# A change to a kernel

A Trainium2 kernel in raw Bass. Each change is traced through the code before it is run; then its result is given, and at the end why.

## The inputs

The reference program's inputs, by name, type and shape:

~~~text
x: float32 [6250, 256]
src: int32 [200000]
dst: int32 [200000]
L0_gnn_Wq: float32 [256, 256]
L0_gnn_bq: float32 [256]
L0_gnn_Wk: float32 [256, 256]
L0_gnn_bk: float32 [256]
L0_gnn_Wv: float32 [256, 256]
L0_gnn_bv: float32 [256]
L0_gnn_Wskip: float32 [256, 256]
L0_gnn_bskip: float32 [256]
L0_gnn_Wo: float32 [256, 256]
L0_gnn_bo: float32 [256]
L0_gnn_W1: float32 [256, 1024]
L0_gnn_b1: float32 [1024]
L0_gnn_W2: float32 [1024, 256]
L0_gnn_b2: float32 [256]
L0_gnn_g1: float32 [256]
L0_gnn_be1: float32 [256]
L0_gnn_g2: float32 [256]
L0_gnn_be2: float32 [256]
~~~

## The kernel

This version passes the check below. Parts that the changes do not touch are left out, as marked.

~~~python
import numpy as np
import concourse.bass as bass
from concourse import mybir
from concourse.alu_op_type import AluOpType as ALU
from contextlib import ExitStack
F32 = mybir.dt.float32
BF16 = mybir.dt.bfloat16
I16 = mybir.dt.int16
I32 = mybir.dt.int32
ACT = mybir.ActivationFunctionType
AX = mybir.AxisListType
DVE = mybir.EngineType.DVE
PE = mybir.EngineType.PE
P = 128
N, D, E = 6250, 256, 200000
H, HD, FF = 8, 32, 1024
HC = HD + 1
KC = D // P
FC = FF // P
NT = -(-N // P)
TAIL = N - (NT - 1) * P
J = 4
GE = J * P
NG = -(-E // GE)
EP = NG * GE
NQ = NG + NT - 1
PC = -(-NQ // P)
NP = PC * P
PAD_DST = 1 << 20
BIG = 1e30
SCALE = float(1.0 / np.sqrt(HD))
NTAB = 3 * J
def at(start, count, size):
    return bass.ds(start * size, count * size)
def wait(eng, sem, n):
    if isinstance(n, int) and n <= 0:
        return
    eng.wait_ge(sem, n)
def top(ap):
    wide = ap.bitcast(BF16)
    return wide[tuple([slice(None)] * (len(wide.shape) - 1) + [slice(1, None, 2)])]
def hold(eng, sem, n, passed):
    if isinstance(n, int) and n <= 0:
        return
    eng.wait_ge(sem, n)
    eng.sem_inc(passed, 1)
def row_bcast(vec, n):
    return bass.AP(vec.tensor, 0, [[0, P], [1, n]])
def project(nc, x, w, kv_dram, Qs, ident, ident_ready):
    with ExitStack() as ctx:
        sb = lambda n, s, d=F32: ctx.enter_context(nc.sbuf_tensor(n, s, d))
        sem = lambda n: ctx.enter_context(nc.semaphore(n))
# ... lines 53 to 59 left out
        psX = ctx.enter_context(nc.psum_tensor("psX", [P, 2, 512], F32))
        psKV = ctx.enter_context(nc.psum_tensor("psKV", [P, 2, 512], F32))
        psQp = ctx.enter_context(nc.psum_tensor("psQp", [P, 2, 512], F32))
# ... lines 63 to 80 left out
            def _(sp):
                def load(t, s, n4):
                    wait(sp, xt_ps, t - 3)
                    last = isinstance(t, int) and t == NT - 1
                    rows = TAIL if last else P
                    sp.dma_start(xin[0:rows, s, :], x[bass.ds(t * P, rows), :]).then_inc(x_in[s], 16)
                tiles(sp, load)
            @block.tensor
            def _(pe):
                pe.wait_ge(ident_ready, 2)
                pe.wait_ge(w_in, 3 * 16)
                def step(t, s, n4):
                    n = (n4 // 4) * 16 + 16 if isinstance(n4, int) else n4 * 4 + 16
                    pe.wait_ge(x_in[s], n)
                    wait(pe, xt_sb, t - 1)
                    for c in range(KC):
                        last = nc.tensor.transpose(psX[:, s % 2, c * P:(c + 1) * P], xin[:, s, c * P:(c + 1) * P], ident[:])
                    last.then_inc(xt_ps, 1)
                    pe.wait_ge(xt_sb, t + 1)
                    wait(pe, q_done, t - 1)
                    for c in range(KC):
                        nc.tensor.matmul(psKV[:, s % 2, :], xT[:, s % 2, c, :], wkv[:, c, :], start=c == 0, stop=c == KC - 1)
                    for c in range(KC):
                        last = nc.tensor.matmul(psQp[:, s % 2, 0:D], xT[:, s % 2, c, :], wq[:, c, :], start=c == 0, stop=c == KC - 1)
                    last.then_inc(proj_ps, 1)
                tiles(pe, step)
            @block.scalar
            def _(act):
                act.dma_start(wkv[:, :, 0:D], w["Wk"].rearrange("(c p) n -> p c n", p=P)).then_inc(w_in, 16)
                act.dma_start(wkv[:, :, D:2 * D], w["Wv"].rearrange("(c p) n -> p c n", p=P)).then_inc(w_in, 16)
                act.dma_start(wq[:], w["Wq"].rearrange("(c p) n -> p c n", p=P)).then_inc(w_in, 16)
                act.dma_start(bkv[:, 0:D], row_bcast(w["bk"], D)).then_inc(b_in, 16)
                act.dma_start(bkv[:, D:2 * D], row_bcast(w["bv"], D)).then_inc(b_in, 16)
                act.dma_start(bq[:], row_bcast(w["bq"], D)).then_inc(b_in, 16)
                def store(t, s, n4):
                    rows = TAIL if isinstance(t, int) and t == NT - 1 else P
                    act.wait_ge(kv_sb, t + 1)
                    act.dma_start(kv_dram[bass.ds(t * P, rows), :], kvo[0:rows, s, :]).then_inc(kv_out[s], 16)
                def step(t, s, n4):
                    act.wait_ge(xt_ps, t + 1)
                    wait(act, proj_ps, t - 1)
                    nc.scalar.copy(xT[:, s % 2].rearrange("p c n -> p (c n)"), psX[:, s % 2, 0:KC * P]).then_inc(xt_sb, 1)
                    if isinstance(t, int) and t == 0:
                        return
                    store(t - 1, (s - 1) % 4, n4)
                tiles(act, step)
                store(NT - 1, (NT - 1) % 4, 0)
                for s in range(4):
                    act.wait_ge(kv_out[s], 16 * len(range(s, NT, 4)))
            @block.vector
            def _(dve):
                dve.wait_ge(b_in, 3 * 16)
                def step(t, s, n4):
                    dve.wait_ge(proj_ps, t + 1)
                    if isinstance(n4, int):
                        if n4:
                            dve.wait_ge(kv_out[s], (n4 // 4) * 16)
                    else:
                        dve.wait_ge(kv_out[s], n4 * 4)
                    nc.vector.tensor_tensor(kvo[:, s, :], psKV[:, s % 2, :], bkv[:], ALU.add).then_inc(kv_sb, 1)
                    nc.vector.tensor_tensor(Qs[:, bass.ds(t, 1), :].rearrange("p a n -> p (a n)"), psQp[:, s % 2, 0:D], bq[:],
                                            ALU.add).then_inc(q_done, 1)
                tiles(dve, step)
def plan(nc, src, dst, srcp, dstp, tq_dram, TAB, IDX, trow, ident, pair_no):
    with ExitStack() as ctx:
        sb = lambda n, s, d=F32: ctx.enter_context(nc.sbuf_tensor(n, s, d))
        sem = lambda n: ctx.enter_context(nc.semaphore(n))
# ... lines 148 to 167 left out
        psB = ctx.enter_context(nc.psum_tensor("psB", [P, 2, 512], F32))
        psT = ctx.enter_context(nc.psum_tensor("psT", [P, 4, 512], F32))
# ... lines 170 to 182 left out
        with nc.Block() as block:
            @block.sync
            def _(sp):
                sp.dma_start(srcp[0:E].rearrange("(a b) -> a b", a=16), src.rearrange("(a b) -> a b", a=16)).then_inc(padded, 16)
                sp.dma_start(dstp[0:E].rearrange("(a b) -> a b", a=16), dst.rearrange("(a b) -> a b", a=16)).then_inc(padded, 16)
                sp.wait_ge(pad_set, 2)
                sp.dma_start(srcp[E:EP][None, :], padi[0:1, 0, 0:EP - E]).then_inc(padded, 16)
                sp.dma_start(dstp[E:EP][None, :], padi[0:1, 1, 0:EP - E]).then_inc(padded, 16)
                with nc.allow_non_contiguous_dma("one element a group"):
                    sp.dma_start(fl[0:1, 0, :], bass.AP(dst.tensor, 0, [[0, 1], [GE, NG]])).then_inc(fl_in, 16)
                    sp.dma_start(fl[0:1, 1, 0:NG - 1], bass.AP(dst.tensor, GE - 1, [[0, 1], [GE, NG - 1]])).then_inc(fl_in, 16)
                    sp.dma_start(fl[0:1, 1, NG - 1:NG], bass.AP(dst.tensor, E - 1, [[0, 1], [1, 1]])).then_inc(fl_in, 16)
                    sp.wait_ge(grp_ready, 2)
                    sp.dma_start(tq_dram.rearrange("(c p) -> p c", p=P), blki[:]).then_inc(tq_out, 16)
                sp.wait_ge(tq_out, 16)
                sp.dma_start(trow[0:1, :], tq_dram[None, 0:NQ + 8]).then_inc(tq_in, 16)
                sp.wait_ge(tq_in, 16)
            @block.vector
            def _(dve):
                k = [0]
                def link(ins):
                    k[0] += 1
                    ins.then_inc(v, 1)
                    dve.wait_ge(v, k[0])
# ... lines 207 to 215 left out
                link(nc.vector.tensor_tensor(start[:, 0, :], incl[:], cnt[:], ALU.subtract))
                nc.vector.tensor_tensor(start[:, 1, :], flf[:, 0, :], start[:, 0, :], ALU.subtract).then_inc(edge_ready, 1)
                dve.wait_ge(bc_ps, 1)
                dve.wait_ge(numbered, 2)
# ... lines 220 to 251 left out
            def _(pool):
                nc.gpsimd.memset(ones[:], 1.0).then_inc(numbered, 1)
                nc.gpsimd.iota(group_no[:], [[1, NG]], base=0, channel_multiplier=0, allow_small_or_imprecise_dtypes=True).then_inc(numbered, 1)
                pool.wait_ge(padded, 4 * 16)
                pool.wait_ge(grp_ready, 1)
                for c in range(PC):
                    for k, lst in ((0, srcp), (1, dstp)):
                        if c or k:
                            pool.wait_ge(rows_in, 16 * (2 * c + k))
                        nc.gpsimd.indirect_dma_start(
                            rows[:, k, c, :], None, lst.rearrange("(a b) -> a b", b=GE),
                            bass.IndirectOffsetOnAxis(ap=grpi[:, c:c + 1], axis=0)).then_inc(rows_in, 16)
            @block.tensor
            def _(pe):
                pe.wait_ge(edge_ready, 1)
                pe.wait_ge(numbered, 2)
                for k in range(2):
                    last = nc.tensor.matmul(psB[:, k, 0:NG], ones[:], start[:, k, :], start=True, stop=True)
                last.then_inc(bc_ps, 1)
                for c in range(PC):
                    pe.wait_ge(edge_ready, 2 + c)
                    for a in range(4):
                        n = c * 4 + a
                        if n >= 4:
                            pe.wait_ge(tr_sb, n - 3)
                        for j in range(J):
                            last = nc.tensor.transpose(psT[:, a, j * P:(j + 1) * P], edge[:, a, j * P:(j + 1) * P], ident[:])
                        last.then_inc(tr_ps, 1)
def edges(nc, kv_dram, Qs, acc, mx, TAB, IDX, trow, ident, iota_row):
    with ExitStack() as ctx:
        sb = lambda n, s, d=F32: ctx.enter_context(nc.sbuf_tensor(n, s, d))
        ps = lambda n, s: ctx.enter_context(nc.psum_tensor(n, s, F32))
        sem = lambda n: ctx.enter_context(nc.semaphore(n))
        R = 6
        kv = sb("kv", [P, R, J, 2 * D])
# ... lines 287 to 289 left out
        oh = sb("oh", [P, R, J, P])
        ohT = sb("ohT", [P, R, J, P])
        prod = sb("prod", [P, J * D])
        lg = sb("lg", [P, 3, J * H])
        msk = sb("msk", [J * H, 2, P])
        run = sb("run", [J * H, 2, P])
        last9 = sb("last9", [P, R, J, H + 1])
        absent = sb("absent", [P, J])
        cand = sb("cand", [P, J, H])
        qmax = sb("qmax", [P, H])
        rest9 = sb("rest9", [P, 2, 2, J, H + 1])
        mnew = sb("mnew", [P, 2, 3, H])
        md = sb("md", [P, R, H])
        arg = sb("arg", [P, 2, J * H])
        cf = sb("cf", [P, R, H])
        msg = sb("msg", [P, 2, J, H, HC])
        psQ = ps("psQ", [P, J * D])
        psHT = ps("psHT", [P, 512])
        psO = ps("psO", [P, 2, 512])
        psL = ps("psL", [P, 512])
        psM = ps("psM", [P, 512])
        psS = ps("psS", [P, 512])
        sLT = psL[0:J * H, 0:P]
        sMK = psM[0:J * H, 0:P]
        sME = psL[:, P:P + J * H]
        sST = psS[:, 0:J * H]
        sNM = psS[:, J * H:J * H + J * (H + 1)]
        names = ("cols_ready idx_ready sq_ready oh_ready oht_ps oht_sb q_half prod_half l_ready mask_ps mask_sb lt_ps scan_done st_ps sl_ready "
                 "nmax_ps sl_whole sl_rest m_rest md_ready msg_last absent_ok cand_ok qmax_ok mnew_ok m_ready m_kept mexp_ps arg_ready p_ready c_ready msg_ready seg_ps acc_scaled acc_done passed").split()
        S = {n: sem(n) for n in names}
        kv_in = [sem(f"kv_in{s}") for s in range(R)]
        init = sem("init")
        FIRST, LEAD, LAG = 7, 4, 4
        TURNS = (NQ - LEAD - FIRST) // R
        def steps(eng, step, reads=None):
            engine = eng.engine
            for i in range(-LEAD, FIRST):
                step(i, i, read_blocks(engine, i, reads), 0, None, None)
            if reads:
                k0, n = reads
                regs = [eng.alloc_register(f"blocks{k}") for k in range(n)]
                eng.load(regs, trow[0:1, FIRST + k0:FIRST + k0 + n])
            with eng.Fori(0, TURNS) as turn:
                i = eng.snap(turn * R + FIRST)
                ts = {k0 + k: eng.snap(r, min_val=0, max_val=NT - 1) for k, r in enumerate(regs)} if reads else {}
                for s in range(R):
                    ahead = (lambda: eng.load(regs, trow[0:1, bass.ds(i + (R + k0), n)])) if reads and s == R - 2 else None
                    step(i + s, FIRST + s, ts, s, turn, ahead)
            for i in range(FIRST + R * TURNS, NQ + LAG):
                step(i, i, read_blocks(engine, i, reads), 0, None, None)
        def has(i, k):
            return not isinstance(i, int) or 0 <= i + k < NQ
# ... lines 342 to 345 left out
            _, ts = nc.values_load_multi_w_load_instructions(trow[0:1, i + ks[0]:i + ks[-1] + 1], engines=[engine], min_val=0, max_val=NT - 1)
            return dict(zip(ks, ts))
        with nc.Block() as block:
            @block.gpsimd
            def _(pool):
                pool.wait_ge(init, 1)
                def gather(q, s, js):
                    for j in js:
                        nc.gpsimd.indirect_dma_start(
                            kv[:, s % R, j, :], None, kv_dram[:, :],
                            bass.IndirectOffsetOnAxis(ap=idx[:, s % R, j:j + 1], axis=0)).then_inc(kv_in[s % R], 16)
                def step(i, s, ts, off, turn, ahead):
                    if has(i, -4):
                        ac = acc[:, bass.ds(ts[off - 4], 1)].rearrange("p a h c -> p (a h) c")
                        pool.wait_ge(S["c_ready"], i - 3)
                        wait(pool, S["acc_done"], i - 4)
                        nc.gpsimd.tensor_tensor(ac, ac, cf[:, (s - 4) % R, :].rearrange("p (h a) -> p h a", a=1).to_broadcast([P, H, HC]), ALU.mult).then_inc(S["acc_scaled"], 1)
                    if has(i, 2):
                        hold(pool, S["idx_ready"], i + 3, S["passed"])
                        hold(pool, S["msg_ready"], i + 3 - R, S["passed"])
                        hold(pool, S["msg_last"], i + 3 - R, S["passed"])
                        gather(i + 2, s + 2, (0, 1))
                    if has(i, -3):
                        pool.wait_ge(S["p_ready"], i - 2)
                        nc.gpsimd.tensor_tensor(msg[:, (s - 3) % 2, J - 1, :, 0:HD], kv[:, (s - 3) % R, J - 1, D:2 * D].rearrange("p (h c) -> p h c", h=H),
                                                msg[:, (s - 3) % 2, J - 1, :, HD:HC].to_broadcast([P, H, HD]), ALU.mult).then_inc(S["msg_last"], 1)
                    if has(i, 2):
                        gather(i + 2, s + 2, (2, 3))
                    if ahead:
                        ahead()
                steps(pool, step, (-4, R))
            @block.scalar
            def _(act):
                def columns(q, s):
                    s = s % R
                    ent = TAB[:, bass.ds(q, 1), :]
                    nc.scalar.copy(idx[:, s, :], IDX[:, bass.ds(q, 1), :].rearrange("p a n -> p (a n)")).then_inc(S["idx_ready"], 1)
                    nc.scalar.copy(cols[:, s, :], ent[:, :, 0:2 * J].rearrange("p a n -> p (a n)"))
                    nc.scalar.copy(last9[:, s, :, H:H + 1], ent[:, :, J:2 * J].rearrange("p a n -> p n a"))
                    nc.scalar.copy(brkb[:, s], ent[:, :, 2 * J:3 * J].rearrange("p a n -> p n a").to_broadcast([P, J, H])).then_inc(S["cols_ready"], 1)
                def onehot(q, s):
                    s = s % R
                    act.wait_ge(S["cols_ready"], q + 1)
                    wait(act, S["seg_ps"], q - R + 1)
                    for j in range(J):
                        last = nc.scalar.activation(oh[:, s, j, :], iota_row[:], ACT.Square, bias=cols[:, s, j:j + 1], scale=-1.0)
                    last.then_inc(S["sq_ready"], 1)
                    act.wait_ge(S["sq_ready"], q + 1)
                    nc.scalar.activation(oh[:, s], oh[:, s], ACT.Relu, bias=1.0, scale=-1.0).then_inc(S["oh_ready"], 1)
                def step(i, s, ts, off, turn, ahead):
                    if has(i, 1):
                        act.wait_ge(S["oht_ps"], i + 2)
                        wait(act, S["mexp_ps"], i + 2 - R)
                        nc.scalar.copy(ohT[:, (s + 1) % R], psHT[:].rearrange("p (j n) -> p j n", j=J)).then_inc(S["oht_sb"], 1)
                    if has(i, 0):
                        act.wait_ge(S["mask_ps"], i + 1)
                        wait(act, S["scan_done"], i - 1)
                        nc.scalar.copy(msk[:, s % 2, :], sMK).then_inc(S["mask_sb"], 1)
                    if has(i, -2):
                        act.wait_ge(S["md_ready"], i - 1)
                        nc.scalar.activation(cf[:, (s - 2) % R, :], md[:, (s - 2) % R, :], ACT.Exp, scale=SCALE).then_inc(S["c_ready"], 1)
                    if has(i, 4):
                        wait(act, S["nmax_ps"], i - 1)
                        columns(i + 4, s + 4)
                    if has(i, 2):
                        onehot(i + 2, s + 2)
                    if has(i, -2):
                        act.wait_ge(S["arg_ready"], i - 1)
                        wait(act, S["seg_ps"], i - 3)
                        nc.scalar.activation(msg[:, s % 2, :, :, HD:HC], arg[:, s % 2, :].rearrange("p (j h a) -> p j h a", j=J, a=1),
                                             ACT.Exp, scale=SCALE).then_inc(S["p_ready"], 1)
                act.wait_ge(init, 1)
                steps(act, step)
            @block.tensor
            def _(pe):
                def expand_q(q, s, t, half):
                    if half == 0:
                        pe.wait_ge(S["oht_sb"], q + 1)
                    wait(pe, S["prod_half"], 2 * q - 1 + half)
                    for j in (2 * half, 2 * half + 1):
                        last = nc.tensor.matmul(psQ[:, j * D:(j + 1) * D], ohT[:, s % R, j, :],
                                                Qs[:, bass.ds(t, 1), :].rearrange("p a n -> p (a n)"), start=True, stop=True)
                    last.then_inc(S["q_half"], 1)
                def step(i, s, ts, off, turn, ahead):
                    t = ts.get(off + 1)
                    if has(i, -1):
                        pe.wait_ge(S["l_ready"], 2 * i)
                        wait(pe, S["arg_ready"], i - 2)
                        nc.tensor.transpose(sLT, lg[:, (s - 1) % 3, :], ident[:]).then_inc(S["lt_ps"], 1)
                    if has(i, 0):
                        pe.wait_ge(S["cols_ready"], i + 1)
                        wait(pe, S["mask_sb"], i)
                        nc.tensor.transpose(sMK, brkb[:, s % R].rearrange("p j h -> p (j h)"), ident[:]).then_inc(S["mask_ps"], 1)
                    if has(i, 1):
                        pe.wait_ge(S["oh_ready"], i + 2)
                        wait(pe, S["oht_sb"], i + 1)
                        for j in range(J):
                            last = nc.tensor.transpose(psHT[:, j * P:(j + 1) * P], oh[:, (s + 1) % R, j, :], ident[:])
                        last.then_inc(S["oht_ps"], 1)
                    if has(i, -4):
                        pe.wait_ge(S["msg_ready"], i - 3)
                        pe.wait_ge(S["msg_last"], i - 3)
                        wait(pe, S["acc_done"], i - 5)
                        for j in range(J):
                            last = nc.tensor.matmul(psO[:, s % 2, 0:H * HC], oh[:, (s - 4) % R, j, :], msg[:, s % 2, j].rearrange("p h c -> p (h c)"),
                                                    start=j == 0, stop=j == J - 1)
                        last.then_inc(S["seg_ps"], 1)
                    if ahead:
                        ahead()
                    if has(i, -1):
                        hold(pe, S["scan_done"], i, S["passed"])
                        hold(pe, S["cand_ok"], i - 1, S["passed"])
                        nc.tensor.transpose(sST, run[:, (s - 1) % 2, :], ident[0:J * H, 0:J * H]).then_inc(S["st_ps"], 1)
                    if has(i, 1):
                        expand_q(i + 1, s + 1, t, 0)
                    if has(i, -2):
                        pe.wait_ge(S["m_ready"], i - 1)
                        for j in range(J):
                            for k in range(3):
                                last = nc.tensor.matmul(sME[:, j * H:(j + 1) * H], top(ohT[:, (s - 2) % R, j, :]), top(mnew[:, s % 2, k, :]), start=k == 0, stop=k == 2)
                        last.then_inc(S["mexp_ps"], 1)
                    if has(i, -1):
                        pe.wait_ge(S["sl_ready"], i)
                        for j in range(J):
                            for k, part in enumerate((last9[:, (s - 1) % R, j, :], rest9[:, (s - 1) % 2, 0, j, :], rest9[:, (s - 1) % 2, 1, j, :])):
                                last = nc.tensor.matmul(sNM[:, j * (H + 1):(j + 1) * (H + 1)], top(oh[:, (s - 1) % R, j, :]), top(part), start=k == 0, stop=k == 2)
                        last.then_inc(S["nmax_ps"], 1)
                    if has(i, 1):
                        expand_q(i + 1, s + 1, t, 1)
                steps(pe, step, (1, R))
            @block.vector
            def _(dve):
                def logits_half(i, s, half):
                    dve.wait_ge(S["q_half"], i * 2 + 1 + half)
                    if half == 0:
                        dve.wait_ge(kv_in[s[0] % R], (s[0] // R + 1) * J * 16 if s[1] is None else s[1] * (J * 16) + (s[0] // R + 1) * J * 16)
                    wait(dve, S["l_ready"], 2 * i - 1 + half)
                    cs, js = slice(2 * half * D, (2 * half + 2) * D), slice(2 * half, 2 * half + 2)
                    nc.vector.tensor_tensor(prod[:, cs].rearrange("p (j n) -> p j n", j=2), psQ[:, cs].rearrange("p (j n) -> p j n", j=2),
                                            kv[:, s[0] % R, js, 0:D], ALU.mult).then_inc(S["prod_half"], 1)
                def sum_half(i, s, half):
                    dve.wait_ge(S["prod_half"], i * 2 + 1 + half)
                    cs, gs = slice(2 * half * D, (2 * half + 2) * D), slice(2 * half * H, (2 * half + 2) * H)
                    nc.vector.tensor_reduce(lg[:, s % 3, gs], prod[:, cs].rearrange("p (g c) -> p g c", c=HD), AX.X, ALU.add).then_inc(S["l_ready"], 1)
                def bc(ap, n):
                    return ap.rearrange("p (a o) -> p a o", o=1).to_broadcast([P, ap.shape[1], n])
                def step(i, s, ts, off, turn, ahead):
                    now, runs, maxima, msgs, sums = has(i, 0), has(i, -1), has(i, -2), has(i, -3), has(i, -4)
                    s1, s2 = s - 1, s - 2
                    if maxima:
                        mcur = mx[:, bass.ds(ts[off - 2], 1), :].rearrange("p a h -> p (a h)")
                        m = mnew[:, s2 % 2]
                        nm = sNM.rearrange("p (j h) -> p j h", j=J)
                    if now:
                        logits_half(i, (s, turn), 0)
                    if maxima:
                        dve.wait_ge(S["nmax_ps"], i - 1)
                        nc.vector.tensor_scalar(absent[:].rearrange("p (j a) -> p j a", a=1), nm[:, :, H:H + 1], BIG, -BIG, ALU.mult, ALU.add).then_inc(S["absent_ok"], 1)
                    if runs:
                        dve.wait_ge(S["lt_ps"], i)
                        dve.wait_ge(S["mask_sb"], i)
                        nc.vector.tensor_tensor_scan(run[:, s1 % 2, :], msk[:, s1 % 2, :], sLT, -BIG, ALU.add, ALU.max).then_inc(S["scan_done"], 1)
                    if maxima:
                        dve.wait_ge(S["absent_ok"], i - 1)
                        nc.vector.tensor_tensor(cand[:], nm[:, :, 0:H], bc(absent[:], H), ALU.add).then_inc(S["cand_ok"], 1)
                    if now:
                        logits_half(i, (s, turn), 1)
                    if maxima:
                        dve.wait_ge(S["cand_ok"], i - 1)
                        nc.vector.tensor_reduce(qmax[:], cand[:].rearrange("p j h -> p h j"), AX.X, ALU.max).then_inc(S["qmax_ok"], 1)
                    if now:
                        sum_half(i, s, 0)
                    if maxima:
                        dve.wait_ge(S["qmax_ok"], i - 1)
                        wait(dve, S["m_kept"], i - 2)
                        nc.vector.tensor_tensor(m[:, 0, :], mcur, qmax[:], ALU.max).then_inc(S["mnew_ok"], 1)
                    if now:
                        sum_half(i, s, 1)
                    if ahead:
                        ahead()
                    if maxima:
                        dve.wait_ge(S["mnew_ok"], i - 1)
                        nc.vector.tensor_tensor(m[:, 1, :], m[:, 0, :], top(m[:, 0, :]), ALU.subtract).then_inc(S["m_rest"], 1)
                        nc.vector.tensor_tensor(md[:, s2 % R, :], mcur, m[:, 0, :], ALU.subtract).then_inc(S["md_ready"], 1)
                    if runs:
                        dve.wait_ge(S["st_ps"], i)
                        nc.vector.tensor_tensor(last9[:, s1 % R, :, 0:H], sST.rearrange("p (j h) -> p j h", j=J), bc(cols[:, s1 % R, J:2 * J], H), ALU.mult).then_inc(S["sl_whole"], 1)
                    if maxima:
                        dve.wait_ge(S["m_rest"], i - 1)
                        nc.vector.tensor_tensor(m[:, 2, :], m[:, 1, :], top(m[:, 1, :]), ALU.subtract).then_inc(S["m_ready"], 1)
                        dve.wait_ge(S["md_ready"], i - 1)
                        nc.vector.tensor_tensor(mcur, m[:, 0, :], m[:, 0, :], ALU.max).then_inc(S["m_kept"], 1)
                    if runs:
                        dve.wait_ge(S["sl_whole"], i)
                        nc.vector.tensor_tensor(rest9[:, s1 % 2, 0], last9[:, s1 % R], top(last9[:, s1 % R]), ALU.subtract).then_inc(S["sl_rest"], 1)
                    if sums:
                        ac = acc[:, bass.ds(ts[off - 4], 1)].rearrange("p a h c -> p (a h) c")
                        dve.wait_ge(S["acc_scaled"], i - 3)
                        dve.wait_ge(S["seg_ps"], i - 3)
                        nc.vector.tensor_tensor(ac, ac, psO[:, s % 2, 0:H * HC].rearrange("p (h c) -> p h c", h=H), ALU.add).then_inc(S["acc_done"], 1)
                    if runs:
                        dve.wait_ge(S["sl_rest"], i)
                        nc.vector.tensor_tensor(rest9[:, s1 % 2, 1], rest9[:, s1 % 2, 0], top(rest9[:, s1 % 2, 0]), ALU.subtract).then_inc(S["sl_ready"], 1)
                    if msgs:
                        dve.wait_ge(S["p_ready"], i - 2)
                        nc.vector.tensor_tensor(msg[:, (s - 3) % 2, 0:J - 1, :, 0:HD], kv[:, (s - 3) % R, 0:J - 1, D:2 * D].rearrange("p j (h c) -> p j h c", h=H),
                                                msg[:, (s - 3) % 2, 0:J - 1, :, HD:HC].to_broadcast([P, J - 1, H, HD]), ALU.mult).then_inc(S["msg_ready"], 1)
                    if maxima:
                        dve.wait_ge(S["mexp_ps"], i - 1)
                        nc.vector.tensor_tensor(arg[:, s % 2, :], lg[:, s2 % 3, :], sME, ALU.subtract).then_inc(S["arg_ready"], 1)
                nc.vector.memset(acc[:].rearrange("p a h c -> p (a h c)"), 0.0)
                nc.vector.memset(mx[:], -BIG).then_inc(init, 1)
                dve.wait_ge(init, 1)
                steps(dve, step, (-4, R + 2))
                dve.wait_ge(S["acc_done"], NQ)
def nodes(nc, x, w, out, acc, ident):
    with ExitStack() as ctx:
        sb = lambda n, s, d=F32: ctx.enter_context(nc.sbuf_tensor(n, s, d))
        ps = lambda n, s: ctx.enter_context(nc.psum_tensor(n, s, F32))
        sem = lambda n: ctx.enter_context(nc.semaphore(n))
        R, FIRST, LAG = 6, 7, 5
        TURNS = (NT - FIRST) // R
# ... lines 568 to 607 left out
        S = {n: sem("n_" + n) for n in names}
        def steps(eng, step):
            for i in range(0, FIRST):
                step(i, i, None)
            with eng.Fori(0, TURNS) as turn:
                i = eng.snap(turn * R + FIRST)
                for s in range(R):
                    step(i + s, FIRST + s, turn)
            for i in range(NT, NT + LAG):
                step(i, i, None)
        def has(i, k):
            return not isinstance(i, int) or 0 <= i + k < NT
        with nc.Block() as block:
            @block.sync
            def _(sp):
                for t, d in ((wsk, "Wskip"), (wo, "Wo"), (w1, "W1")):
                    sp.dma_start(t[:], w[d].rearrange("(c p) n -> p c n", p=P)).then_inc(w_in, 16)
                sp.dma_start(w2[:], w["W2"].rearrange("(c p) n -> p c n", p=P)).then_inc(w_in, 16)
                for n, t in rows.items():
                    sp.dma_start(t[:], row_bcast(w[n], D)).then_inc(w_in, 16)
                with nc.allow_non_contiguous_dma("a bias by partitions"):
                    sp.dma_start(b1c[:], w["b1"].rearrange("(c p) -> p c", p=P)).then_inc(w_in, 16)
                def load(t, s, r=P):
                    wait(sp, S["zz_ready"], t - R + 1)
                    sp.dma_start(xin[0:r, s % R, :], x[bass.ds(t * P, r), :]).then_inc(x_in[s % R], 16)
                for t in range(R):
                    load(t, t)
                with sp.Fori(R, NT - R, R) as i:
                    for s in range(R):
                        load(i + s, s)
                load(NT - 1, NT - 1, TAIL)
                assert NT % R == 1
# ... lines 640 to 642 left out
                def turn_over(dst, src_, done):
                    for c in range(KC):
                        last = nc.tensor.transpose(dst[:, c * P:(c + 1) * P], src_[:, c * P:(c + 1) * P], ident[:])
                    last.then_inc(done, 1)
# ... lines 647 to 689 left out
                def root(k, t):
                    act.wait_ge(S[f"stat{k}"], t + 1)
                    nc.scalar.activation(sd[:, k, :], ag[:, k, 1:2], ACT.Sqrt, bias=eps[:]).then_inc(S[f"root{k}"], 1)
# ... lines 693 to 724 left out
            def _(pool):
                def step(i, s, turn):
                    if has(i, 0):
                        pool.wait_ge(x_in[s % R], (s // R + 1) * 16 if turn is None else turn * 16 + (s // R + 1) * 16)
                        wait(pool, S["y_read"], i - 1)
                        nc.gpsimd.tensor_tensor(xb[:, s % 2, :], xin[:, s % R, :], rows["bo"][:], ALU.add).then_inc(S["xb_ready"], 1)
                    if has(i, -4):
                        t = i - 4
                        pool.wait_ge(S["n2_ready"], t + 1)
                        nc.gpsimd.tensor_tensor(z[:], z[:], rows["g2"][:], ALU.mult).then_inc(S["pv"], 1)
                        pool.wait_ge(S["pv"], (i - 4) * 2 + 1)
                        nc.gpsimd.tensor_tensor(z[:], z[:], rows["be2"][:], ALU.add).then_inc(S["pv"], 1)
                        pool.wait_ge(S["pv"], (i - 4) * 2 + 2)
                        wait(pool, S["o_ready"], t - 1)
                        nc.gpsimd.tensor_tensor(zz[:, s % 2, :], z[:], xin[:, (s - 4) % R, :], ALU.add).then_inc(S["zz_ready"], 1)
                    if has(i, -1):
                        t = i - 1
                        pool.wait_ge(S["n1_ready"], i)
                        nc.gpsimd.tensor_tensor(y2[:], y2[:], rows["g1"][:], ALU.mult).then_inc(S["p1"], 1)
                        pool.wait_ge(S["p1"], i)
                        wait(pool, S["x1t_ps"], i - 2)
                        nc.gpsimd.tensor_tensor(x1[:, (s - 1) % 2, :], y2[:], rows["be1"][:], ALU.add).then_inc(S["x1_ready"], 1)
                        pool.wait_ge(S["x1_ready"], i)
                        wait(pool, S["z_read"], i - R)
                        nc.gpsimd.tensor_tensor(x1b[:, (s - 1) % R, :], x1[:, (s - 1) % 2, :], rows["b2"][:], ALU.add).then_inc(S["x1b_ready"], 1)
                    if has(i, -5):
                        store(i - 5, s - 5, P)
                def store(t, s, r):
                    pool.wait_ge(S["o_ready"], t + 1)
                    if isinstance(t, int) and t == NT - 1:
                        r = TAIL
                    pool.dma_start(out[bass.ds(t * P, r), :], ob[0:r, s % 2, :]).then_inc(out_done[s % 2], 16)
                pool.wait_ge(w_in, 12 * 16)
                steps(pool, step)
                pool.wait_ge(out_done[0], 16 * len(range(0, NT, 2)))
                pool.wait_ge(out_done[1], 16 * len(range(1, NT, 2)))
            @block.vector
            def _(dve):
# ... lines 763 to 773 left out
                def step(i, s, turn):
# ... lines 775 to 778 left out
                    if has(i, -4):
# ... lines 780 to 782 left out
                        wait(dve, S["zz_ready"], t)
                        nc.vector.tensor_tensor(z[:], x1b[:, (s - 4) % R, :], pF[:, 0:D], ALU.add).then_inc(S["z_read"], 1)
                        dve.wait_ge(S["z_read"], t + 1)
                        stats(1, t, z[:])
# ... lines 787 to 794 left out
                    if has(i, 0):
                        ac = acc[:, bass.ds(i, 1)].rearrange("p a h c -> p (a h) c")
                        nc.vector.tensor_scalar(den[:].rearrange("p (h a) -> p h a", a=1), ac[:, :, HD:HC], 1e-16, None, ALU.add).then_inc(S["den1"], 1)
                        dve.wait_ge(S["den1"], i + 1)
                        nc.vector.reciprocal(den[:], den[:]).then_inc(S["den2"], 1)
                    if has(i, -4):
                        normed(1, i - 4, z[:], z[:]).then_inc(S["n2_ready"], 1)
                    if has(i, 0):
                        dve.wait_ge(S["den2"], i + 1)
                        nc.vector.tensor_tensor(att[:].rearrange("p (h c) -> p h c", h=H), ac[:, :, 0:HD],
                                                den[:].rearrange("p (h a) -> p h a", a=1).to_broadcast([P, H, HD]), ALU.mult).then_inc(S["att1"], 1)
                        dve.wait_ge(S["att1"], i + 1)
                        nc.vector.tensor_tensor(att[:], att[:], rows["bskip"][:], ALU.add).then_inc(S["att2"], 1)
                        dve.wait_ge(S["att2"], i + 1)
                        dve.wait_ge(S["skip_ps"], i + 1)
                        wait(dve, S["sat_ps"], i - 1)
                        nc.vector.tensor_tensor(sa[:, s % 2, :], att[:], pS[:, 0:D], ALU.add).then_inc(S["sa_ready"], 1)
                    if has(i, -1):
                        t = i - 1
                        dve.wait_ge(S["wo_ps"], i)
                        dve.wait_ge(S["xb_ready"], i)
                        nc.vector.tensor_tensor(y[:], xb[:, (s - 1) % 2, :], pB[:, 0:D], ALU.add).then_inc(S["y_read"], 1)
                        dve.wait_ge(S["y_read"], i)
                        stats(0, t, y[:])
# ... lines 819 to 821 left out
def gnn_program(nc, x, src, dst, w, out):
    kv_dram = nc.dram_tensor("kv_table", (N, 2 * D), F32, kind="Internal").ap()
    srcp = nc.dram_tensor("src_padded", (EP,), I32, kind="Internal").ap()
    dstp = nc.dram_tensor("dst_padded", (EP,), I32, kind="Internal").ap()
    tq_dram = nc.dram_tensor("pair_block", (NP,), I32, kind="Internal").ap()
    with ExitStack() as ctx:
        sb = lambda n, s, d=F32: ctx.enter_context(nc.sbuf_tensor(n, s, d))
        ident = sb("ident", [P, P])
        iota_row = sb("iota_row", [P, P])
        pair_no = sb("pair_no", [P, PC])
        acc = sb("acc", [P, NT, H, HC])
        ready = ctx.enter_context(nc.semaphore("const_ready"))
        with ExitStack() as c2:
            sb2 = lambda n, s, d=F32: c2.enter_context(nc.sbuf_tensor(n, s, d))
            Qs = sb2("Qs", [P, NT, D])
            mx = sb2("mx", [P, NT, H])
            TAB = sb2("TAB", [P, NQ, NTAB], BF16)
            IDX = sb2("IDX", [P, NQ, J], I16)
            trow = sb2("trow", [1, NQ + 8], I32)
            with nc.Block() as block:
                @block.gpsimd
                def _(pool):
                    nc.gpsimd.memset(ident[:], 0.0).then_inc(ready, 1)
                    pool.wait_ge(ready, 1)
                    nc.gpsimd.affine_select(ident[:], ident[:], [[-1, P]], ALU.not_equal, 1.0, base=0, channel_multiplier=1).then_inc(ready, 1)
                    nc.gpsimd.iota(iota_row[:], [[1, P]], base=0, channel_multiplier=0, allow_small_or_imprecise_dtypes=True)
                    nc.gpsimd.iota(pair_no[:], [[P, PC]], base=0, channel_multiplier=1, allow_small_or_imprecise_dtypes=True)
            project(nc, x, w, kv_dram, Qs, ident, ready)
            plan(nc, src, dst, srcp, dstp, tq_dram, TAB, IDX, trow, ident, pair_no)
            edges(nc, kv_dram, Qs, acc, mx, TAB, IDX, trow, ident, iota_row)
        nodes(nc, x, w, out, acc, ident)
_W = ["Wq", "bq", "Wk", "bk", "Wv", "bv", "Wskip", "bskip", "Wo", "bo", "W1", "b1", "W2", "b2", "g1", "be1", "g2", "be2"]
def kernel(**inputs):
    import numpy as _np
    import concourse.bacc as _bacc
    from concourse import mybir as _mybir
    from concourse.bass_utils import run_bass_kernel_spmd as _run
    nc = _bacc.Bacc("TRN2", target_bir_lowering=False, num_devices=1)
    arrays, aps = {}, {}
    for name in ["x", "src", "dst"] + ["L0_gnn_" + n for n in _W]:
        a = _np.ascontiguousarray(inputs[name])
        arrays["in_" + name] = a
        aps[name] = nc.dram_tensor("in_" + name, a.shape, _mybir.dt.from_np(a.dtype), kind="ExternalInput").ap()
    out = nc.dram_tensor("out", (N, D), F32, kind="ExternalOutput").ap()
    gnn_program(nc, aps["x"], aps["src"], aps["dst"], {n: aps["L0_gnn_" + n] for n in _W}, out)
    r = _run(nc, [arrays], core_ids=[0])
    return r.results[0]["out"]
~~~

## The check

Each version is built for the chip and then run in the instruction-level simulator with its race detector on. The run must end, and the outputs must be finite and agree with the reference within bounds. A version can fail by a data race, a semaphore race, a deadlock, NaN or inf, wrong values, a read of memory that it has not written, or a refusal by the build. The simulator fills memory that was never written with NaN and refuses most reads of bytes that still belong to an earlier tile.

## Change 1, to the kernel above

~~~diff
--- before.py
+++ after.py
@@ -277,7 +277,7 @@
                         for j in range(J):
                             last = nc.tensor.transpose(psT[:, a, j * P:(j + 1) * P], edge[:, a, j * P:(j + 1) * P], ident[:])
                         last.then_inc(tr_ps, 1)
-def edges(nc, kv_dram, Qs, acc, mx, TAB, IDX, trow, ident, iota_row):
+def edges(nc, kv_dram, Qs, acc, mx, TAB, IDX, trow, ident, minus_ident, iota_row):
     with ExitStack() as ctx:
         sb = lambda n, s, d=F32: ctx.enter_context(nc.sbuf_tensor(n, s, d))
         ps = lambda n, s: ctx.enter_context(nc.psum_tensor(n, s, F32))
@@ -299,12 +299,11 @@
         qmax = sb("qmax", [P, H])
         rest9 = sb("rest9", [P, 2, 2, J, H + 1])
         mnew = sb("mnew", [P, 2, 3, H])
-        md = sb("md", [P, R, H])
-        arg = sb("arg", [P, 2, J * H])
+        md = sb("md", [P, 2, H])
         cf = sb("cf", [P, R, H])
         msg = sb("msg", [P, 2, J, H, HC])
         psQ = ps("psQ", [P, J * D])
-        psHT = ps("psHT", [P, 512])
+        psHT = ctx.enter_context(nc.psum_tensor("psHT", [P, J * P], BF16))
         psO = ps("psO", [P, 2, 512])
         psL = ps("psL", [P, 512])
         psM = ps("psM", [P, 512])
@@ -315,7 +314,7 @@
         sST = psS[:, 0:J * H]
         sNM = psS[:, J * H:J * H + J * (H + 1)]
         names = ("cols_ready idx_ready sq_ready oh_ready oht_ps oht_sb q_half prod_half l_ready mask_ps mask_sb lt_ps scan_done st_ps sl_ready "
-                 "nmax_ps sl_whole sl_rest m_rest md_ready msg_last absent_ok cand_ok qmax_ok mnew_ok m_ready m_kept mexp_ps arg_ready p_ready c_ready msg_ready seg_ps acc_scaled acc_done passed").split()
+                 "nmax_ps sl_whole sl_rest m_rest md_ready absent_ok cand_ok qmax_ok mnew_ok m_ready m_kept mexp_ps p_ready c_ready msg_ready seg_ps acc_scaled acc_done passed").split()
         S = {n: sem(n) for n in names}
         kv_in = [sem(f"kv_in{s}") for s in range(R)]
         init = sem("init")
@@ -349,8 +348,8 @@
             @block.gpsimd
             def _(pool):
                 pool.wait_ge(init, 1)
-                def gather(q, s, js):
-                    for j in js:
+                def gather(q, s):
+                    for j in range(J):
                         nc.gpsimd.indirect_dma_start(
                             kv[:, s % R, j, :], None, kv_dram[:, :],
                             bass.IndirectOffsetOnAxis(ap=idx[:, s % R, j:j + 1], axis=0)).then_inc(kv_in[s % R], 16)
@@ -363,14 +362,7 @@
                     if has(i, 2):
                         hold(pool, S["idx_ready"], i + 3, S["passed"])
                         hold(pool, S["msg_ready"], i + 3 - R, S["passed"])
-                        hold(pool, S["msg_last"], i + 3 - R, S["passed"])
-                        gather(i + 2, s + 2, (0, 1))
-                    if has(i, -3):
-                        pool.wait_ge(S["p_ready"], i - 2)
-                        nc.gpsimd.tensor_tensor(msg[:, (s - 3) % 2, J - 1, :, 0:HD], kv[:, (s - 3) % R, J - 1, D:2 * D].rearrange("p (h c) -> p h c", h=H),
-                                                msg[:, (s - 3) % 2, J - 1, :, HD:HC].to_broadcast([P, H, HD]), ALU.mult).then_inc(S["msg_last"], 1)
-                    if has(i, 2):
-                        gather(i + 2, s + 2, (2, 3))
+                        gather(i + 2, s + 2)
                     if ahead:
                         ahead()
                 steps(pool, step, (-4, R))
@@ -403,19 +395,24 @@
                         nc.scalar.copy(msk[:, s % 2, :], sMK).then_inc(S["mask_sb"], 1)
                     if has(i, -2):
                         act.wait_ge(S["md_ready"], i - 1)
-                        nc.scalar.activation(cf[:, (s - 2) % R, :], md[:, (s - 2) % R, :], ACT.Exp, scale=SCALE).then_inc(S["c_ready"], 1)
+                        nc.scalar.activation(cf[:, (s - 2) % R, :], md[:, s % 2, :], ACT.Exp, scale=SCALE).then_inc(S["c_ready"], 1)
                     if has(i, 4):
                         wait(act, S["nmax_ps"], i - 1)
                         columns(i + 4, s + 4)
+                    if ahead:
+                        ahead()
+                    if has(i, -4):
+                        act.wait_ge(S["seg_ps"], i - 3)
+                        nc.scalar.copy(acc[:, bass.ds(ts[off - 4], 1)].rearrange("p a h c -> p (a h c)"), psO[:, s % 2, 0:H * HC]).then_inc(S["acc_done"], 1)
                     if has(i, 2):
                         onehot(i + 2, s + 2)
                     if has(i, -2):
-                        act.wait_ge(S["arg_ready"], i - 1)
+                        act.wait_ge(S["mexp_ps"], i - 1)
                         wait(act, S["seg_ps"], i - 3)
-                        nc.scalar.activation(msg[:, s % 2, :, :, HD:HC], arg[:, s % 2, :].rearrange("p (j h a) -> p j h a", j=J, a=1),
-                                             ACT.Exp, scale=SCALE).then_inc(S["p_ready"], 1)
+                        nc.scalar.activation(msg[:, s % 2, :, :, HD:HC], sME.rearrange("p (j h a) -> p j h a", j=J, a=1),
+                                             ACT.Exp, scale=-SCALE).then_inc(S["p_ready"], 1)
                 act.wait_ge(init, 1)
-                steps(act, step)
+                steps(act, step, (-4, R))
             @block.tensor
             def _(pe):
                 def expand_q(q, s, t, half):
@@ -430,7 +427,7 @@
                     t = ts.get(off + 1)
                     if has(i, -1):
                         pe.wait_ge(S["l_ready"], 2 * i)
-                        wait(pe, S["arg_ready"], i - 2)
+                        wait(pe, S["p_ready"], i - 2)
                         nc.tensor.transpose(sLT, lg[:, (s - 1) % 3, :], ident[:]).then_inc(S["lt_ps"], 1)
                     if has(i, 0):
                         pe.wait_ge(S["cols_ready"], i + 1)
@@ -440,16 +437,17 @@
                         pe.wait_ge(S["oh_ready"], i + 2)
                         wait(pe, S["oht_sb"], i + 1)
                         for j in range(J):
-                            last = nc.tensor.transpose(psHT[:, j * P:(j + 1) * P], oh[:, (s + 1) % R, j, :], ident[:])
+                            last = nc.tensor.transpose(psHT[:, j * P:(j + 1) * P], top(oh[:, (s + 1) % R, j, :]), top(ident[:]))
                         last.then_inc(S["oht_ps"], 1)
                     if has(i, -4):
                         pe.wait_ge(S["msg_ready"], i - 3)
-                        pe.wait_ge(S["msg_last"], i - 3)
                         wait(pe, S["acc_done"], i - 5)
                         for j in range(J):
-                            last = nc.tensor.matmul(psO[:, s % 2, 0:H * HC], oh[:, (s - 4) % R, j, :], msg[:, s % 2, j].rearrange("p h c -> p (h c)"),
-                                                    start=j == 0, stop=j == J - 1)
-                        last.then_inc(S["seg_ps"], 1)
+                            nc.tensor.matmul(psO[:, s % 2, 0:H * HC], oh[:, (s - 4) % R, j, :], msg[:, s % 2, j].rearrange("p h c -> p (h c)"),
+                                                    start=j == 0, stop=False)
+                        pe.wait_ge(S["acc_scaled"], i - 3)
+                        nc.tensor.matmul(psO[:, s % 2, 0:H * HC], ident[:], acc[:, bass.ds(ts[off - 4], 1)].rearrange("p a h c -> p (a h c)"),
+                                         start=False, stop=True).then_inc(S["seg_ps"], 1)
                     if ahead:
                         ahead()
                     if has(i, -1):
@@ -460,9 +458,11 @@
                         expand_q(i + 1, s + 1, t, 0)
                     if has(i, -2):
                         pe.wait_ge(S["m_ready"], i - 1)
+                        wait(pe, S["p_ready"], i - 2)
                         for j in range(J):
+                            nc.tensor.matmul(sME[:, j * H:(j + 1) * H], minus_ident[:], lg[:, (s - 2) % 3, j * H:(j + 1) * H], start=True, stop=False)
                             for k in range(3):
-                                last = nc.tensor.matmul(sME[:, j * H:(j + 1) * H], top(ohT[:, (s - 2) % R, j, :]), top(mnew[:, s % 2, k, :]), start=k == 0, stop=k == 2)
+                                last = nc.tensor.matmul(sME[:, j * H:(j + 1) * H], top(ohT[:, (s - 2) % R, j, :]), top(mnew[:, s % 2, k, :]), start=False, stop=k == 2)
                         last.then_inc(S["mexp_ps"], 1)
                     if has(i, -1):
                         pe.wait_ge(S["sl_ready"], i)
@@ -472,7 +472,7 @@
                         last.then_inc(S["nmax_ps"], 1)
                     if has(i, 1):
                         expand_q(i + 1, s + 1, t, 1)
-                steps(pe, step, (1, R))
+                steps(pe, step, (-4, R + 5))
             @block.vector
             def _(dve):
                 def logits_half(i, s, half):
@@ -485,12 +485,14 @@
                                             kv[:, s[0] % R, js, 0:D], ALU.mult).then_inc(S["prod_half"], 1)
                 def sum_half(i, s, half):
                     dve.wait_ge(S["prod_half"], i * 2 + 1 + half)
+                    if half == 0:
+                        wait(dve, S["mexp_ps"], i - 2)
                     cs, gs = slice(2 * half * D, (2 * half + 2) * D), slice(2 * half * H, (2 * half + 2) * H)
                     nc.vector.tensor_reduce(lg[:, s % 3, gs], prod[:, cs].rearrange("p (g c) -> p g c", c=HD), AX.X, ALU.add).then_inc(S["l_ready"], 1)
                 def bc(ap, n):
                     return ap.rearrange("p (a o) -> p a o", o=1).to_broadcast([P, ap.shape[1], n])
                 def step(i, s, ts, off, turn, ahead):
-                    now, runs, maxima, msgs, sums = has(i, 0), has(i, -1), has(i, -2), has(i, -3), has(i, -4)
+                    now, runs, maxima, msgs = has(i, 0), has(i, -1), has(i, -2), has(i, -3)
                     s1, s2 = s - 1, s - 2
                     if maxima:
                         mcur = mx[:, bass.ds(ts[off - 2], 1), :].rearrange("p a h -> p (a h)")
@@ -526,7 +528,7 @@
                     if maxima:
                         dve.wait_ge(S["mnew_ok"], i - 1)
                         nc.vector.tensor_tensor(m[:, 1, :], m[:, 0, :], top(m[:, 0, :]), ALU.subtract).then_inc(S["m_rest"], 1)
-                        nc.vector.tensor_tensor(md[:, s2 % R, :], mcur, m[:, 0, :], ALU.subtract).then_inc(S["md_ready"], 1)
+                        nc.vector.tensor_tensor(md[:, s2 % 2, :], mcur, m[:, 0, :], ALU.subtract).then_inc(S["md_ready"], 1)
                     if runs:
                         dve.wait_ge(S["st_ps"], i)
                         nc.vector.tensor_tensor(last9[:, s1 % R, :, 0:H], sST.rearrange("p (j h) -> p j h", j=J), bc(cols[:, s1 % R, J:2 * J], H), ALU.mult).then_inc(S["sl_whole"], 1)
@@ -538,26 +540,17 @@
                     if runs:
                         dve.wait_ge(S["sl_whole"], i)
                         nc.vector.tensor_tensor(rest9[:, s1 % 2, 0], last9[:, s1 % R], top(last9[:, s1 % R]), ALU.subtract).then_inc(S["sl_rest"], 1)
-                    if sums:
-                        ac = acc[:, bass.ds(ts[off - 4], 1)].rearrange("p a h c -> p (a h) c")
-                        dve.wait_ge(S["acc_scaled"], i - 3)
-                        dve.wait_ge(S["seg_ps"], i - 3)
-                        nc.vector.tensor_tensor(ac, ac, psO[:, s % 2, 0:H * HC].rearrange("p (h c) -> p h c", h=H), ALU.add).then_inc(S["acc_done"], 1)
                     if runs:
                         dve.wait_ge(S["sl_rest"], i)
                         nc.vector.tensor_tensor(rest9[:, s1 % 2, 1], rest9[:, s1 % 2, 0], top(rest9[:, s1 % 2, 0]), ALU.subtract).then_inc(S["sl_ready"], 1)
                     if msgs:
                         dve.wait_ge(S["p_ready"], i - 2)
-                        nc.vector.tensor_tensor(msg[:, (s - 3) % 2, 0:J - 1, :, 0:HD], kv[:, (s - 3) % R, 0:J - 1, D:2 * D].rearrange("p j (h c) -> p j h c", h=H),
-                                                msg[:, (s - 3) % 2, 0:J - 1, :, HD:HC].to_broadcast([P, J - 1, H, HD]), ALU.mult).then_inc(S["msg_ready"], 1)
-                    if maxima:
-                        dve.wait_ge(S["mexp_ps"], i - 1)
-                        nc.vector.tensor_tensor(arg[:, s % 2, :], lg[:, s2 % 3, :], sME, ALU.subtract).then_inc(S["arg_ready"], 1)
+                        nc.vector.tensor_tensor(msg[:, (s - 3) % 2, :, :, 0:HD], kv[:, (s - 3) % R, :, D:2 * D].rearrange("p j (h c) -> p j h c", h=H),
+                                                msg[:, (s - 3) % 2, :, :, HD:HC].to_broadcast([P, J, H, HD]), ALU.mult).then_inc(S["msg_ready"], 1)
                 nc.vector.memset(acc[:].rearrange("p a h c -> p (a h c)"), 0.0)
                 nc.vector.memset(mx[:], -BIG).then_inc(init, 1)
                 dve.wait_ge(init, 1)
-                steps(dve, step, (-4, R + 2))
-                dve.wait_ge(S["acc_done"], NQ)
+                steps(dve, step, (-2, R))
 def nodes(nc, x, w, out, acc, ident):
     with ExitStack() as ctx:
         sb = lambda n, s, d=F32: ctx.enter_context(nc.sbuf_tensor(n, s, d))
@@ -827,6 +820,7 @@
     with ExitStack() as ctx:
         sb = lambda n, s, d=F32: ctx.enter_context(nc.sbuf_tensor(n, s, d))
         ident = sb("ident", [P, P])
+        minus_ident = sb("minus_ident", [P, P])
         iota_row = sb("iota_row", [P, P])
         pair_no = sb("pair_no", [P, PC])
         acc = sb("acc", [P, NT, H, HC])
@@ -841,14 +835,16 @@
             with nc.Block() as block:
                 @block.gpsimd
                 def _(pool):
+                    nc.gpsimd.memset(minus_ident[:], 0.0)
                     nc.gpsimd.memset(ident[:], 0.0).then_inc(ready, 1)
                     pool.wait_ge(ready, 1)
+                    nc.gpsimd.affine_select(minus_ident[:], minus_ident[:], [[-1, P]], ALU.not_equal, -1.0, base=0, channel_multiplier=1)
                     nc.gpsimd.affine_select(ident[:], ident[:], [[-1, P]], ALU.not_equal, 1.0, base=0, channel_multiplier=1).then_inc(ready, 1)
                     nc.gpsimd.iota(iota_row[:], [[1, P]], base=0, channel_multiplier=0, allow_small_or_imprecise_dtypes=True)
                     nc.gpsimd.iota(pair_no[:], [[P, PC]], base=0, channel_multiplier=1, allow_small_or_imprecise_dtypes=True)
             project(nc, x, w, kv_dram, Qs, ident, ready)
             plan(nc, src, dst, srcp, dstp, tq_dram, TAB, IDX, trow, ident, pair_no)
-            edges(nc, kv_dram, Qs, acc, mx, TAB, IDX, trow, ident, iota_row)
+            edges(nc, kv_dram, Qs, acc, mx, TAB, IDX, trow, ident, minus_ident, iota_row)
         nodes(nc, x, w, out, acc, ident)
 _W = ["Wq", "bq", "Wk", "bk", "Wv", "bv", "Wskip", "bskip", "Wo", "bo", "W1", "b1", "W2", "b2", "g1", "be1", "g2", "be2"]
 def kernel(**inputs):
~~~

### Trace

1. Hunks in order.
   - `edges` gains the parameter `minus_ident`.
   - `md` goes from R=6 slots to 2; `arg` goes; `psHT` becomes [P, 512] BF16 (1024 bytes).
   - Semaphores `msg_last` and `arg_ready` go.
   - Pool: `gather` issues four DMAs at once; its last-column multiply goes.
   - ACT: `cf` reads `md[s%2]`; ACT copies `psO` into `acc` (`acc_done`); the exponential reads `sME` with `scale=-SCALE`; reads (-4, R).
   - PE: `sLT` waits on `p_ready`; bf16 transposes into `psHT`; an extra `ident` x `acc` matmul closes `psO`; `minus_ident` x `lg` opens each `sME` group; reads (-4, R+5).
   - DVE: `sum_half` waits on `mexp_ps`; the `acc` add, the `arg` subtract and the closing `acc_done` wait go; all four message columns are its own; reads (-2, R).
   - `minus_ident` is built on Pool.

2. Constants: NG=391, NT=49, NQ=439, TURNS=(439-4-7)//6=71, so the loop covers i=7..432 and the tail 433..442. Register keys: ACT uses `off-4`, -4..1, given -4..1. PE uses `off-4` and `off+1`, -4..6, given -4..6 (11 keys). DVE uses `off-2`, -2..3, given -2..3. The last `ahead` of PE reads `trow` 429..439, and `trow` holds NQ+8=447. `read_blocks` is partly left out; the first step needing a key is one where `has` is true.

3. `minus_ident`: who writes it first? Pool's memset, then `affine_select` after `pool.wait_ge(ready, 1)`. That count comes from the later `ident` memset, not its own. Each Q7 core finishes its share of one instruction before starting the next, and the semaphore joins all eight cores, as the Trainium skill's GPSIMD page states. The partitions are the same per core, so the memset has landed. The fill is -1.0 on the diagonal. The first reader is PE two Blocks later, past Pool's further work in `plan`.

4. `psHT`: input `top(oh)` is bf16 and output bf16, with `top(ident[:])` bf16. `oh` holds 0 or 1 after Relu, so the upper half is exact. Each transpose writes 128 elements from a 256-byte boundary in unit step; the skill's PSUM page makes aligned even runs land in place. ACT reads bf16 from PSUM, legal, and casts to `ohT`. Does `psO` still start on a bank? `psHT` is now half a bank; if placement did not pad, `psO` slot 0 (1056 bytes) would cross a bank. No printed line shows the placement in raw allocation; it stays a residual doubt.

5. `psO` at step i, block q=i-4. PE waits `msg_ready` i-3, then `acc_done` i-5 (q=i-6, the same slot). Four matmuls, `start` only at j=0; then `acc_scaled` >= i-3, which is this q; then the `ident` matmul closes and raises `seg_ps`. No other group opens in that bank between them. Pool scaled after `acc_done` i-4 (q=i-5), so a repeated block reads the fresh sum. ACT copies after `seg_ps` i-3, and PE's read of `acc` is over by then. The first `acc` values are zeros, set before `init`, which ACT and Pool wait on. The product with zeros off the diagonal stays finite.

6. Last `acc` copy: q=438 at i=442; nobody waits for `acc_done`=439 now. Is `nodes` unordered? DVE's final `Qs` write in `project` likewise has no waiter inside its Block for the last `q_done` (PE waits `t - 1`), yet PE reads `Qs` in `edges`; `iota_row` carries no increment either. The Block end is therefore what orders engine work in this program, and the copy is an engine instruction inside the Block.

7. `psL` holds `sLT` and `sME`. At step i PE writes `sLT` (q=i-1) after `p_ready` i-2, so ACT has finished `sME` of q=i-3. `sME` for q=i-2 comes after `hold` on `scan_done` i, so DVE has finished `sLT`. ACT reads `sME` after `mexp_ps` i-1; PE's next write to the bank, step i+1, waits `p_ready` i-1, the same read. DVE's next scan needs that `lt_ps`. No two engines meet in the bank. Each group starts once and its three bf16 matmuls add; the next j's clearing concerns finished columns.
   Sign: `sME` = m - lg and exp(-SCALE*(m-lg)) equals the old value. Padding rows have zero one-hots, giving exp(SCALE*lg), as before.

8. `lg` has 3 slots. DVE's write of q=i replaces q=i-3, last read by PE's `minus_ident` matmul. `wait(dve, S["mexp_ps"], i - 2)` is exactly that block's count, and half 1 follows it. PE reads q=i-2 after having waited `l_ready` 2i-2 a step before.

9. `md` has 2 slots: DVE at step i writes slot (i-2)%2 over q=i-4, read by ACT's `cf` at ACT step i-2. Is there an order? DVE's message multiply at step i-1 waited `p_ready` i-3, raised by ACT's exponential in step i-2, issued after that `cf`. ScalarE is strict FIFO in the skill's TensorE page, and the code already takes a later ACT increment for earlier copies (`cols` under `cols_ready`). At i=440, step 439 waited `p_ready` 437, so the tail holds too.

10. Waits lost with `arg`: DVE's `mexp_ps` i-1 guarded `mnew`. Writing q=i-2 replaces q=i-4; `sum_half` in the same step waited `mexp_ps` i-2, which covers it. For i=439 the wait was at step 438 (436, q=435). For i=440 it needs q=437's count 438-1=437, and `p_ready` 437 at step 439 follows it through ACT.
    `msg` column writes by DVE follow `p_ready`, and ACT's exponential waited `seg_ps` i-3, so PE's reading of the slot is over. `kv` slots: `hold` on `msg_ready` i-3 now covers all four columns.

11. Deadlock: middle trip i=100. DVE's `sum_half` waits `mexp_ps` 98, from PE step 99. That needs `m_ready` 98 and `scan_done` 99, both DVE step 99; `p_ready` 97, ACT step 98; and the `psO` group with `msg_ready` 96 (DVE step 98) and `acc_scaled` 96 (Pool step 99). Pool needs `c_ready` 96 (ACT step 97) and `acc_done` 95 (ACT step 98). ACT step 99's copy waits `seg_ps` 96, PE step 99, which has already issued the transposes that ACT needed first. Every edge goes to an earlier step or an earlier place in the same step. For the first trips, integer counts of zero or less are skipped.

12. Space: printed tensors of `edges` with the outer ones: `acc` 51744, `Qs` 50176, `kv` 49152, `oh` and `ohT` 24576, `TAB` 10536, `msg` 8448, `prod` 4096, `IDX` 3512, `msk` and `run` 2048, `trow` 1788, `mx` 1568, the two tables and `minus_ident` 1536, `last9` 864, `rest9` 576, `lg` 384, the small rest about 640: about 211644. The three left-out tensors, about 1 KiB by their use, give about 212700 against about 208 KiB. The change adds 512 and frees 256+128, so 128 net. It seems to fit, narrowly; padding and hidden lines keep it from being exact.

13. Weighing: no certain fault emerges. Residual doubts are the half-bank `psHT` and the narrow space, both build matters. The riskiest new access is DVE's write of the two-slot `md`, closed by `dve.wait_ge(S["p_ready"], i - 2)` of the step before. The version is expected to pass.

Verdict before the run: it passes the check (chance of passing: 77 in 100).

### Result

The version passed the check.

## Why change 1 passed

A near version failed with a data race:

~~~text
PsumBankConflict: PSUM bank conflict (core 0): PE WRITE(psL) and the earlier Activation READ(psL) both use PSUM bank 5, partitions 0-31, and nothing orders them: the earlier instruction is Activation instruction #6245 and engine PE is only synchronized with Activation instructions through #6244.
Prior Instruction I-2245 : ACT Activation wait:S[seg_ps]>=436 out=[dt.float32@msg_set+1088:[[2112, 128], [33, 32]]] in=[dt.float32@psL_set+128:[[512, 128], [1, 32]], 0, -0.17677669529663687, 0] func=ActivationFunctionType.Exp  update:S[p_ready]++1
[cut]
~~~

From that version to this one:

~~~diff
--- before.py
+++ after.py
@@ -459,4 +459,5 @@
                     if has(i, -2):
                         pe.wait_ge(S["m_ready"], i - 1)
+                        wait(pe, S["p_ready"], i - 2)
                         for j in range(J):
                             nc.tensor.matmul(sME[:, j * H:(j + 1) * H], minus_ident[:], lg[:, (s - 2) % 3, j * H:(j + 1) * H], start=True, stop=False)
~~~

The change lets ACT read `sME` directly, so `psL` is written by PE and read by ACT. The easiest place to break is PE's tail step i=440. In ordinary steps the `sLT` transpose comes first and its `wait(pe, S["p_ready"], i - 2)` orders PE after ACT's previous read. At i=440 `has(i, -1)` is false (440-1=439=NQ), so that transpose and its wait are skipped, but `has(i, -2)` still holds and PE writes `sME` for q=438.

The line added before the `minus_ident` matmuls waits for `p_ready` 438, which the exponential of ACT step 439 raises. The near version lacks only that line. Its message names ACT's Exp with `S[seg_ps]>=436`, that is i=439, raising `S[p_ready]`, against a PE write to `psL` in bank 5. The PE write's step is not printed; i=440 follows from the code. `m_ready` 439 does not help, since DVE waits `p_ready` 438 only later in its step 440.

In the kernel before the change DVE read `sME` in the `arg` subtract, and the next step's `m_ready` came after it in DVE's queue. The deciding rule, no two engines in one bank and quadrant unordered, comes from the message and the Trainium skill's PSUM page.

On a chip. No chip run of this version is shown, and a pass in the simulator leaves that open.

The trace in hindsight. Step 7 reached the needed order: "PE's next write to the bank, step i+1, waits `p_ready` i-1". It never worked the tail, where only the added wait does this, and step 1 did not list that wait; step 13 named `md` instead. Two counts are false. Step 3 puts the first reader of `minus_ident` "two Blocks later"; it is in `edges`, at least three Blocks after the constants, with those of `project` and `plan` between, and the conclusion stands. Step 10 says "needs q=437's count 438-1=437": the `mnew` slot written at i=440 last held q=436, whose `mexp_ps` count is 437, so the closing survives. Step 6 rested on an inference about the Block end, step 12 on left-out tensors. The pass settles the space doubt. Step 4's doubt on `psHT` closes too: the message puts `sME` in bank 5, where a full bank for `psHT` places it; half a bank would put it in bank 4.

To carry over. When a PSUM read moves to another engine, check the pipeline's drain steps separately: a wait attached to an earlier write of the same bank disappears once that write's guard turns false while a later write still runs.
